# A change to a kernel

A Trainium2 kernel in raw Bass. Each change is traced through the code before it is run; then its result is given, and at the end why.

## The inputs

From the reference program:

~~~python
kernel_name = 'mk_vit_tower_postln_d1_tok_img256_r4_991035'
~~~

The reference program's inputs, by name, type and shape:

~~~text
x: float32 [16, 3, 128, 128]
L0_tok_conv_w: float32 [64, 3, 16, 16]
L0_tok_conv_b: float32 [64]
L0_tok_ln_w: float32 [64]
L0_tok_ln_b: float32 [64]
L0_tok_qkv_w: float32 [192, 64]
L0_tok_qkv_b: float32 [192]
L0_tok_proj_w: float32 [64, 64]
L0_tok_proj_b: float32 [64]
L0_tok_ff_w1: float32 [256, 64]
L0_tok_ff_b1: float32 [256]
L0_tok_ff_w2: float32 [64, 256]
L0_tok_ff_b2: float32 [64]
L0_attn_Wq: float32 [64, 64]
L0_attn_bq: float32 [64]
L0_attn_Wk: float32 [64, 64]
L0_attn_bk: float32 [64]
L0_attn_Wv: float32 [64, 64]
L0_attn_bv: float32 [64]
L0_attn_beta: float32 [2]
L0_ffn_ln1_w: float32 [64]
L0_ffn_ln2_w: float32 [64]
L0_ffn_wq: float32 [64, 64]
L0_ffn_wk: float32 [32, 64]
L0_ffn_wv: float32 [32, 64]
L0_ffn_wo: float32 [64, 64]
L0_ffn_router_w: float32 [8, 64]
L0_ffn_w1: float32 [8, 170, 64]
L0_ffn_w2: float32 [8, 64, 170]
L0_ffn_w3: float32 [8, 170, 64]
~~~

## The kernel

This version passes the check below. Parts that the changes do not touch are left out, as marked.

~~~python
import math
from contextlib import ExitStack
import concourse.bass as bass
from concourse import mybir
ALU = mybir.AluOpType
ACT = mybir.ActivationFunctionType
AX = mybir.AxisListType.X
F32 = mybir.dt.float32
F32R = mybir.dt.float32r
BF16 = mybir.dt.bfloat16
P = 128
B, C, IMG, PATCH = 16, 3, 128, 16
GRID = IMG // PATCH
N = GRID * GRID
D = 64
HALF = 64
COLS = B * N * D // P
HC = COLS // 2
# ... lines 19 to 24 left out
NE, HID = 8, 170
REST = HID - P
PER_REST = P // REST
RESTS = -(-NE // PER_REST)
CH = RESTS + NE
UPBUF = 3
def experts_of(chunk):
    if chunk < RESTS:
        return range(chunk * PER_REST, min((chunk + 1) * PER_REST, NE))
    return range(chunk - RESTS, chunk - RESTS + 1)
DOWN_AT = [D * n for n in range(CH + 1)]
EPS = 1e-5
EPS_RMS = 1e-6
XW = 2 * COLS + D
PAIR = 4 * HC
PACK_A = dict(ident=P, conv_b=1, centring=P, pos=N, ln_w=1, ln_b=1, ln2=1)
PACK_B = dict(ff1=FF, ff1_b=2, ff2=2 * D, ff2_b=1, wq=P, wk=P, wv=P, proj=P, bq=2, bk=1, bv=1, bp=1,
# ... lines 42 to 45 left out
PACK_D = dict(up=2 * CH * P)
PACK_E = dict(down=DOWN_AT[CH])
# ... lines 48 to 56 left out
def build(nc, x0, x1, pack_a, pack_b, pack_c, pack_d, pack_e, out):
    with ExitStack() as ctx:
# ... lines 59 to 61 left out
        def sem(name):
            if name not in made:
                made[name] = ctx.enter_context(nc.semaphore(name))
            return made[name]
        idle_bf = sb("idle_bf", [P, 512], BF16)
        PS = ctx.enter_context(nc.psum_tensor("PS", [P, 8, 512], F32))
# ... lines 68 to 70 left out
        up_w = sb("up_w", [P, 2 * CH * P])
        up_hi = sb("up_hi", [P, 2 * CH * P], F32R)
        up_lo = sb("up_lo", [P, 2 * CH * P], F32R)
        down_w = sb("down_w", [P, DOWN_AT[CH]])
        def a(name):
            return A[:, columns(PACK_A, name)]
        def b(name):
            return Bp[:, columns(PACK_B, name)]
# ... lines 79 to 81 left out
        shared_f = sb("shared_f", [P, 4 * COLS])
        shared_h = sb("shared_h", [P, CH * 2 * COLS])
        x0_sb = shared_x[:, 0:KCH // 2 * (PAIR + 2 * D)].rearrange("q (n c) -> q n c", n=KCH // 2)
        x1_sb = shared_x[:, KCH // 2 * (PAIR + 2 * D):KCH * XW].rearrange("q (n c) -> q n c", n=KCH // 2)
        kf = sb("kf", [P, COLS])
        emb = kf
        means = sb("means", [P, DOWN_AT[CH] // D])
        squares = sb("squares", [P, COLS])
        normed = sb("normed", [P, COLS])
# ... lines 91 to 100 left out
        h0 = sb("h0", [P, COLS])
        hidden = shared_f[:, :].rearrange("q (m s c) -> q m s c", m=2, s=2)
        f1 = sb("f1", [P, COLS])
        h2 = sb("h2", [P, COLS])
        h3 = sb("h3", [P, COLS])
        qf = sb("qf", [P, COLS])
# ... lines 107 to 111 left out
        shifted = sb("shifted", [P, 2, COLS])
        probs = sb("probs", [P, 2, COLS])
        attended = sb("attended", [P, COLS])
        bias = sb("bias", [P, N])
        q2_bias = sb("q2_bias", [P, 1])
        q2 = qf
        k2 = sb("k2", [P, COLS])
        v2 = sb("v2", [P, W8, D + 1])
        s2 = sb("s2", [P, COLS])
        on = s2[:, :].rearrange("q (w d) -> q w d", d=D)
        s2_top = sb("s2_top", [P, W8])
        s2_shift = sb("s2_shift", [P, COLS])
# ... lines 124 to 127 left out
        h4 = sb("h4", [P, COLS])
        h4n = kf
        h4f = h0
        rope = shared_f[:, :].rearrange("q (k c) -> q k c", k=4)
        kr = sb("kr", [P, COLS])
# ... lines 133 to 138 left out
        h5 = f1
        h45 = attended
# ... lines 141 to 145 left out
        gate = shared_f[:, 0:UPBUF * COLS].rearrange("q (k c) -> q k c", k=UPBUF)
        hh = shared_h[:, 0:CH * 2 * COLS].rearrange("q (c s t) -> q c s t", c=CH, s=2)
        small = {k: sb("r_" + k, [P, 8, NE]) for k in
                 ("logits", "shift", "silu_minus", "silu_plus", "over_plus", "minus_exp", "rank1", "below1", "others", "more", "rank2",
                  "below2", "below", "chosen", "weights")}
        few = {k: sb("r_" + k, [P, 8]) for k in
               ("top", "sum", "first_rank", "second", "second_rank", "total", "total_eps", "rtotal")}
        route_parts = sb("route_parts", [P, 4, 4, 2, 2 * NE])
# ... lines 154 to 159 stand in the diff
        total = k2
        h6 = kf
        out_sb = normed
        CONSTS = (1.0, EPS, EPS_RMS, EPS_RMS * EPS, -1.0)
        def const(value):
            n = CONSTS.index(value)
            return consts[:, n:n + 1]
        values_and_centring = Cp[:, columns(PACK_C, "av").start:columns(PACK_C, "centring").stop]
        def two_products(g, k):
            return PS[:, 4 * g + 2, :].rearrange("q (u k c) -> q u k c", u=2, k=2)[:, :, k]
        def tiles(t):
            return t[:, :].rearrange("q (t d) -> q t d", d=D)
        def half(t, g):
            return t[:, g * HC:(g + 1) * HC]
        def vo_part(h2, p, g):
            return vo[HALF * h2:HALF * h2 + HALF, p, 4 * g:4 * g + 4, :, h2, 0:HD]
        def vo3_part(h2, p, g):
            return vo3[HALF * h2:HALF * h2 + HALF, p, 4 * g:4 * g + 4, :, h2, 0:FHD]
# ... lines 178 to 189 stand in the diff
        ROUTE_AT = 6
        ROUTE_TURN = 2 * CH - 2
        CENTRED_BANKS = (6, 7)
        QKV_AT = (((0, 0), (1, 0), (4, 0)), ((1, 0), (5, HC), (5, 0)))
        FFN1_BANKS = (6, 1)
        block = ctx.enter_context(nc.Block())
        @block.sync
        def _(sp):
# ... lines 198 to 203 left out
            sp.dma_start(up_w[:, :], pack_d).then_inc(sem("up_w_loaded"), 16)
# ... lines 205 to 207 left out
            for g in range(2):
                sp.wait_ge(sem("out_normed"), g + 1)
                sp.dma_start(rows[0][:, 2 * g:2 * g + 2], tiles(out_sb).rearrange("q (u s) d -> q u s d", s=2)[:, 2 * g:2 * g + 2, 0])\
# ... lines 211 to 213 left out
        def _(pe):
            mm, tp = nc.tensor.matmul, nc.tensor.transpose
            ident = a("ident")
            def stay_awake(n, bank, cols=512):
                for _ in range(n):
                    mm(PS[:, bank, 0:cols], idle_bf[:, 0:P], idle_bf[:, 0:cols], start=True, stop=True)
            def conv_products(g, n):
                pe.wait_ge(sem(f"x_loaded{g}_{n}"), 16)
                piece = x1_sb if g else x0_sb
                for k in range(2):
                    for s in range(2):
                        m = mm(PS[HALF * s:HALF * s + HALF, 4 + g, 0:HC], x0_sb[:, n, PAIR + k * D:PAIR + (k + 1) * D],
# ... lines 226 to 232 stand in the diff
                    t = mm(PS[:, CENTRED_BANKS[g], (u % 2) * P:(u % 2 + 1) * P], emb[:, u * P:(u + 1) * P], a("centring"),
                           start=True, stop=True)
                t.then_inc(sem("emb_centred"), 1)
            def turn_embedding(g):
                pe.wait_ge(sem("ln0_normed"), g + 1)
                for u in (2 * g, 2 * g + 1):
                    t = tp(PS[:, 4 + g, (u % 2) * P:(u % 2 + 1) * P], normed[:, u * P:(u + 1) * P], ident)
                t.then_inc(sem("emb_turned"), 1)
# ... lines 241 to 252 left out
                        r = slice(HALF * s, HALF * s + HALF)
                        t = mm(PS[r, bank, 0:HC], b("ff2")[:, m * D:(m + 1) * D],
                               hidden[:, m, s, g * HC:(g + 1) * HC], start=(m == 0), stop=(m == 1))
                t.then_inc(sem(name + "_down"), 1)
            def values(src, w, wide, bank, g):
                for u in (2 * g, 2 * g + 1):
                    at = (u % 2) * 2 * wide
                    t = mm(PS[:, bank, at:at + 2 * wide], src[:, u * P:(u + 1) * P], w, start=True, stop=True)
# ... lines 261 to 267 stand in the diff
                values(f1, b("wv"), D, 4 + g, g).then_inc(sem("v1_mm"), 1)
            def scores1(w):
                if w % 4 == 0:
                    pe.wait_ge(sem("q1_act"), w // 4 + 1)
                    pe.wait_ge(sem("k1_act"), w // 4 + 1)
                    pe.wait_ge(sem("k1_dve"), 3 * (w // 4 + 1))
                if w >= 2:
                    pe.wait_ge(sem("att1_shifted"), w - 1)
# ... lines 276 to 301 left out
                               vo[:, of % 2, (w // 2) * 2 + s, ch].rearrange("q e d -> q (e d)"), start=True, stop=True)
                t.then_inc(sem("att1_mixed"), 1)
            def mixed_to_features(name, bank, g):
                pe.wait_ge(sem(name + "_divided"), g + 1)
                for k in range(2):
                    t = tp(PS[:, bank, k * P:(k + 1) * P], s2[:, (2 * g + k) * P:(2 * g + k + 1) * P], ident)
                t.then_inc(sem(name + "_back"), 1)
            def project1(g):
# ... lines 310 to 316 stand in the diff
            conv_products(0, 1)
            stay_awake(1, 3)
            conv_products(0, 2)
            stay_awake(2, 3, 256)
            pe.wait_ge(sem("pack_a_loaded"), 16)
            centre_embedding(0)
            conv_products(1, 0)
            conv_products(1, 1)
# ... lines 325 to 330 left out
            ffn_down("ffn1", 0, FFN1_BANKS[0])
# ... lines 332 to 339 left out
            ffn_down("ffn1", 1, FFN1_BANKS[1])
# ... lines 341 to 375 left out
            for g in range(2):
                pe.wait_ge(sem("q2_act"), g + 1)
                mm(PS[:, 4 * g, 0:HC].rearrange("q (w n) -> q w n", n=N), ident, bias[:, :].unsqueeze(1).to_broadcast([P, 4, N]),
# ... lines 379 to 415 left out
            def turned_pair(g, pair):
                pe.wait_ge(sem("h4f_ready"), g + 1)
                for n, name in enumerate(pair):
                    t = mm(PS[:, 1 + 4 * g + (pair[0] == "fq"), n * HC:(n + 1) * HC], c(name), half(h4f, g), start=True, stop=True)
# ... lines 420 to 459 left out
            def open3(g):
                pe.wait_ge(sem("h4_ready"), g + 1)
                mm(PS[:, 4 * g, 0:HC], ident, half(h4, g), start=True, stop=True, skip_group_check=True)
# ... lines 463 to 516 left out
            for n in range(2 * CH):
                g, ch = n // CH, n % CH
# ... lines 519 to 528 left out
                if n >= UPBUF:
                    pe.wait_ge(sem("hh_ready"), n - UPBUF + 1)
                moving = xf[:, g].rearrange("q s c -> q (s c)")
                for v in range(2):
                    at = (2 * ch + v) * P
                    up = PS[:, UP_BANKS[n % UPBUF][v], :]
                    mm(up, up_hi[:, at:at + P], moving, start=True, stop=False)
                    mm(up, up_lo[:, at:at + P], moving, start=False, stop=True).then_inc(sem("up_mm"), 1)
            def expert_down(e, bank, tok):
                pe.wait_ge(sem("hh_ready"), CH + RESTS + e + 1)
                ch = RESTS + e
                for s in range(2):
                    t = mm(PS[HALF * s:HALF * s + HALF, bank, tok], down_w[:, DOWN_AT[ch]:DOWN_AT[ch] + D], hh[:, ch, s, tok],
# ... lines 542 to 548 stand in the diff
                        t = mm(PS[HALF * s:HALF * s + HALF, REST_BANKS[g], tok], down_w[:, DOWN_AT[ch]:DOWN_AT[ch] + D], hh[:, ch, s, tok],
                               start=(ch == 0), stop=(ch == RESTS - 1))
                t.then_inc(sem("rest_mm"), 1)
            def spread_routes(e):
                rows = slice(4 * NE * (e % 4), 4 * NE * (e % 4 + 1))
                mm(PS[:, SPREAD_BANKS[e], :], pick[rows, e, :], route_rows[rows, :], start=True, stop=True)\
                    .then_inc(sem("routes_spread"), 1)
            def spread_rests(t, group):
                rows = slice(4 * NE * group, 4 * NE * (group + 1))
                mm(PS[0:PER_REST * REST, REST_SPREAD_BANKS[t], :], pick_rest[rows, t, :], route_rows[rows, :], start=True, stop=True)\
                    .then_inc(sem("rests_spread"), 1)
            def turn_total(g):
                pe.wait_ge(sem("total_ready"), g + 1)
                for u in (2 * g, 2 * g + 1):
                    t = tp(PS[:, FINAL_BANKS[g], (u % 2) * P:(u % 2 + 1) * P], total[:, u * P:(u + 1) * P], ident)
                t.then_inc(sem("total_turned"), 1)
# ... lines 565 to 599 stand in the diff
            pe.wait_ge(sem("expert_weighted"), 3)
# ... lines 601 to 606 stand in the diff
            turn_total(1)
        @block.scalar
        def _(act):
            f = nc.scalar.activation
            def bring_table(func):
                f(table_use[:, :], const(1.0), func)
            def roots(name, dst, factor, eps):
                for g in range(2):
                    act.wait_ge(sem(name + "_sq_sum"), g + 1)
                    f(dst[:, 4 * g:4 * g + 4], sq_sums[:, 4 * g:4 * g + 4], ACT.Sqrt, scale=factor, bias=const(eps))\
                        .then_inc(sem(name + "_std"), 1)
            def gelus(name, u_banks, g, between=None):
                act.wait_ge(sem(name + "_up"), g + 1)
                for m in range(2):
                    if m == 1 and between:
                        between()
# ... lines 623 to 635 stand in the diff
            f(std[:, 0:4], sq_sums[:, 0:4], ACT.Sqrt, scale=1.0 / D, bias=const(EPS)).then_inc(sem("ln0_std"), 1)
            bring_table(ACT.Gelu_apprx_tanh)
# ... lines 638 to 644 stand in the diff
                    t = f(q_groups[:, 4 * g:4 * g + 4, h, :], PS[:, QKV_AT[g][0][0], 0:HC].rearrange("q (w n) -> q w n", n=N), ACT.Identity,
                          scale=b("group_mask")[:, h:h + 1], bias=b("bq")[:, h:h + 1])
                t.then_inc(sem("q1_act"), 1)
            def last_slot1(g):
                act.wait_ge(sem("kf_ready"), g + 1)
                f(k_slots[:, 4 * g:4 * g + 4, SLOTS - 1, :], half(kf, g).rearrange("q (w n) -> q w n", n=N), ACT.Copy,
                  scale=b("slot_mask")[:, SLOTS - 1:SLOTS]).then_inc(sem("k1_act"), 1)
            def values1(g):
                act.wait_ge(sem("v1_mm"), g + 1)
                src = PS[HALF:P, 4 + g, 0:HC].rearrange("q (t c e d) -> q t c e d", t=4, c=4, e=2)
                for h2_ in range(2):
                    t = f(vo_part(h2_, 1, g), src[:, :, :, h2_, :], ACT.Copy)
                t.then_inc(sem("v1_act"), 1)
            queries1(0)
            last_slot1(0)
            act.wait_ge(sem("vo_set"), 3)
            values1(0)
# ... lines 662 to 668 stand in the diff
                if w >= 2:
                    act.wait_ge(sem("att1_mixed"), w - 1)
                f(probs[:, w % 2, :], PS[:, w % 2, :], ACT.Exp, scale=scale1).then_inc(sem("att1_probs"), 1)
                if w == 0:
                    queries1(1)
                if w == 1:
                    last_slot1(1)
                if w == 2:
                    values1(1)
            for g in range(2):
                act.wait_ge(sem("att1_back"), g + 1)
                f(half(attended, g), PS[:, g, 0:HC], ACT.Copy).then_inc(sem("att1_ready"), 1)
# ... lines 681 to 683 left out
            for g in range(2):
                act.wait_ge(sem("q2_mm"), g + 1)
                f(half(q2, g), PS[:, 4 * g, 0:HC], ACT.Identity, scale=float(D) ** -0.5, bias=q2_bias[:, :])\
# ... lines 687 to 692 left out
            for g in range(2):
                act.wait_ge(sem("ln1_in"), g + 1)
                f(half(squares, g), half(sum2, g), ACT.Square).then_inc(sem("ln1_squared"), 1)
                at = slice(4 * g, 4 * g + 4)
                act.wait_ge(sem("ln1_sq_sum"), g + 1)
                f(std_rms[:, at], sq_sums[:, at], ACT.Sqrt, scale=(1.0 + EPS_RMS) / D, bias=const(EPS_RMS * EPS))\
                    .then_inc(sem("rms1_std"), 1)
            for g in range(2):
                act.wait_ge(sem("h4_turned"), g + 1)
                f(half(h4f, g), PS[:, 4 * g, 0:HC], ACT.Copy, scale=c("ln1")).then_inc(sem("h4f_ready"), 1)
                if g == 0:
                    bring_table(ACT.Exp)
            for g in range(2):
                act.wait_ge(sem("kr_ready"), g + 1)
                for h in range(2):
                    t = f(k3_heads[:, 4 * g:4 * g + 4, h, :], half(kr, g).rearrange("q (w n) -> q w n", n=N),
                          ACT.Copy, scale=c("fhead_mask")[:, h:h + 1])
                t.then_inc(sem("k3_ready"), 1)
            scale3 = float(FHD) ** -0.5
            def values3(g):
                act.wait_ge(sem("v3_mm"), g + 1)
                for h2_ in range(2):
                    for p in range(2):
                        src = PS[HALF * p:HALF * (p + 1), 3 + 4 * g, 0:P].rearrange(
                            "q (t c d) -> q t c d", t=4, c=FKV)
                        t = f(vo3_part(h2_, p, g), src, ACT.Copy)
# ... lines 719 to 724 left out
            def attended_copy3(g):
                act.wait_ge(sem("att3_back"), g + 1)
                f(half(attended3, g), PS[:, 3 + 4 * g, 0:HC], ACT.Copy).then_inc(sem("att3_ready"), 1)
            def squares3(g):
                act.wait_ge(sem("fo_mm"), g + 1)
                f(half(squares, g), PS[:, 4 * g, 0:HC], ACT.Square, scale=float(D) ** -0.5).then_inc(sem("rms2_squared"), 1)
            def high_part(g):
                act.wait_ge(sem("rms2_normed"), g + 1)
                f(parts[:, 4 * g:4 * g + 4, 0, :].bitcast(F32R), tiles(h5n)[:, 4 * g:4 * g + 4], ACT.Copy)\
                    .then_inc(sem("high_ready"), 1)
            def turned_copy(g):
                act.wait_ge(sem("parts_turned"), g + 1)
                f(xf[:, g, 1, :], PS[:, TURNED_BANKS[1][g], 0:HC], ACT.Copy).then_inc(sem("xf_ready1"), 1)
# ... lines 738 to 751 left out
            for n in range(2 * CH):
                act.wait_ge(sem("up_mm"), 2 * n + 1)
                if n >= UPBUF:
                    act.wait_ge(sem("hh_ready"), n - UPBUF + 1)
                f(gate[:, n % UPBUF, :], PS[:, UP_BANKS[n % UPBUF][0], :], ACT.Silu).then_inc(sem("gated"), 1)
# ... lines 757 to 759 left out
                    turned_copy(1)
                if n == ROUTE_AT + 2:
                    act.wait_ge(sem("logits_read"), 1)
                    f(small["silu_plus"][:, :, :], small["shift"][:, :, :], ACT.Silu, scale=-1.0, bias=const(1.0))\
                        .then_inc(sem("router_silu"), 1)
                if n == ROUTE_AT + 3:
                    f(small["silu_minus"][:, :, :], small["shift"][:, :, :], ACT.Silu, bias=const(-1.0))\
                        .then_inc(sem("router_silu"), 1)
# ... lines 768 to 773 stand in the diff
                    act.wait_ge(sem("expert_weighted"), e - 3)
                f(spread_w[:, e % 4, :], PS[:, SPREAD_BANKS[e], :], ACT.Copy).then_inc(sem("routes_out"), 1)
            for g in range(2):
                if g == 0:
                    bring_table(ACT.Sqrt)
                act.wait_ge(sem("h6_ready"), g + 1)
                f(half(squares, g), half(h6, g), ACT.Square).then_inc(sem("lnf_squared"), 1)
            roots("lnf", std, 1.0 / D, EPS)
            rows = out.rearrange("(s u p) n d -> s (p n) u d", s=2, p=2)
            for g in range(2):
                act.wait_ge(sem("out_normed"), g + 1)
                act.dma_start(rows[1][:, 2 * g:2 * g + 2], tiles(out_sb).rearrange("q (u s) d -> q u s d", s=2)[:, 2 * g:2 * g + 2, 1])\
                    .then_inc(sem("stored"), 16)
# ... lines 787 to 796 stand in the diff
            for h2_ in range(2):
                pool.wait_ge(sem("vo_set"), h2_ + 1)
                g_.memset(vo[HALF * h2_:HALF * h2_ + HALF, :, :, :, h2_, HD:HD + 1], 1.0).then_inc(sem("vo_set"), 1)
            pool.wait_ge(sem("vo_set"), 3)
            g_.memset(vo3[:, :, :, :, :, :], 0.0).then_inc(sem("vo_set"), 1)
            for h2_ in range(2):
                pool.wait_ge(sem("vo_set"), h2_ + 4)
                g_.memset(vo3[HALF * h2_:HALF * h2_ + HALF, :, :, :, h2_, FHD:FHD + 1], 1.0).then_inc(sem("vo_set"), 1)
            pool.wait_ge(sem("vo_set"), 6)
            pool.wait_ge(sem("ln0_sq_sum"), 2)
            g_.tensor_scalar(std[:, 4:8], sq_sums[:, 4:8], 1.0 / D, EPS, ALU.mult, ALU.add).then_inc(sem("variance"), 1)
            pool.wait_ge(sem("variance"), 1)
            g_.tensor_tensor(rstd[:, 4:8], std[:, 4:8], minus_half[:, 4:8], ALU.pow).then_inc(sem("ln0_rstd"), 1)
            pool.wait_ge(sem("pack_a_loaded"), 16)
            pool.wait_ge(sem("pack_c_loaded"), 16)
            g_.tensor_scalar(router_s[:, :], c("router"), a("ln2"), None, ALU.mult).then_inc(sem("router_made"), 1)
            pool.wait_ge(sem("router_made"), 1)
            g_.tensor_copy(router_parts[:, 0], router_s[:, :]).then_inc(sem("router_made"), 1)
            pool.wait_ge(sem("router_made"), 2)
            g_.tensor_tensor(router_parts[:, 1], router_s[:, :], router_parts[:, 0].bitcast(F32),
                             ALU.subtract).then_inc(sem("router_made"), 1)
            g_.tensor_copy(causal_bf[:, :].rearrange("q (t n) -> q t n", t=4),
                           c("causal").unsqueeze(1).to_broadcast([P, 4, 2 * N])).then_inc(sem("masks_made"), 1)
            g_.tensor_copy(ident_bf[:, :], a("ident")).then_inc(sem("masks_made"), 1)
            pool.wait_ge(sem("ln1_sq_sum"), 2)
            g_.tensor_scalar(std[:, :], sq_sums[:, :], 1.0 / D, EPS, ALU.mult, ALU.add).then_inc(sem("variance"), 1)
            pool.wait_ge(sem("variance"), 2)
            g_.tensor_tensor(rstd[:, :], std[:, :], minus_half[:, :], ALU.pow).then_inc(sem("ln1_rstd"), 2)
            for g in range(2):
                pool.wait_ge(sem("rope_q"), g + 1)
                g_.tensor_tensor(half(q3, g), half(rope[:, 2], g), half(rope[:, 3], g), ALU.add).then_inc(sem("q3_ready"), 1)
            for g in range(2):
                at = slice(4 * g, 4 * g + 4)
                pool.wait_ge(sem("rms2_sq_sum"), g + 1)
                g_.tensor_scalar(std_rms[:, at], sq_sums[:, at], EPS_RMS, None, ALU.add).then_inc(sem("variance"), 1)
                pool.wait_ge(sem("variance"), 3 + g)
                g_.tensor_tensor(rstd_rms[:, at], std_rms[:, at], minus_half[:, at], ALU.pow).then_inc(sem("rms2_rstd"), 1)
            g_.tensor_copy(pick_rest[:, :, :].rearrange("k t (n j) -> k (t n) j", n=PER_REST),
                           c("pick_rest").unsqueeze(2).to_broadcast([P, 2 * RESTS * PER_REST, REST]))
            g_.tensor_copy(pick[:, :, :].rearrange("k e (s d) -> k e s d", d=D),
                           c("pick").rearrange("k (e s) -> k e s", s=2).unsqueeze(3).to_broadcast([P, NE, 2, D]))\
                .then_inc(sem("masks_made"), 1)
            def pair(dst, x0, x1, op):
                return g_.tensor_tensor(small[dst][:, :, :], small[x0][:, :, :], x1, op)
# ... lines 841 to 849 left out
            pair("minus_exp", "silu_minus", small["over_plus"][:, :, :], ALU.mult).then_inc(helped, 1)
# ... lines 851 to 853 left out
            pair("below2", "rank2", spread("second_rank"), ALU.subtract).then_inc(helped, 1)
            pool.wait_ge(helped, 4)
            pair("below", "below1", small["below2"][:, :, :], ALU.mult).then_inc(helped, 1)
            pool.wait_ge(routed, 13)
            pair("weights", "chosen", spread("rtotal"), ALU.mult).then_inc(helped, 1)
            routes = small["weights"][:, :, :].rearrange("q (u s) e -> q u (s e)", s=2)
            pool.wait_ge(helped, 6)
            four = routes.unsqueeze(2).to_broadcast([P, 4, 4, 2 * NE])
# ... lines 862 to 867 stand in the diff
            sum_pair(0, 1)
            pool.wait_ge(sem("expert_weighted"), 4)
            sum_pair(2, 3)
            pool.wait_ge(sem("pairs_summed"), 2)
            sum_pair(0, 2)
            pool.wait_ge(sem("pairs_summed"), 3)
            pool.wait_ge(sem("experts_summed"), 1)
            sum_pair(0, 4)
        @block.vector
        def _(ve):
            v = nc.vector
            def block_sums(name, w, n):
                v.reduce_sum(means[:, 0:n], w.rearrange("q (n d) -> q n d", d=D), AX).then_inc(sem(name + "_sum"), 1)
            def less_means(name, w, n):
                blocks = w.rearrange("q (n d) -> q n d", d=D)
                ve.wait_ge(sem(name + "_sum"), 1)
                return v.scalar_tensor_tensor(out=blocks, in0=means[:, 0:n].unsqueeze(2).to_broadcast([P, n, D]),
                                              scalar=-1.0 / D, in1=blocks, op0=ALU.mult, op1=ALU.add)
# ... lines 886 to 888 left out
            def sum_squares(name, g):
                ve.wait_ge(sem(name + "_squared"), g + 1)
                v.reduce_sum(sq_sums[:, 4 * g:4 * g + 4], tiles(squares)[:, 4 * g:4 * g + 4], AX)\
                    .then_inc(sem(name + "_sq_sum"), 1)
            def invert(name, g, dst, src):
                ts = slice(4 * g, 4 * g + 4)
                ve.wait_ge(sem(name + "_std"), g + 1)
                v.reciprocal(dst[:, ts], src[:, ts]).then_inc(sem(name + "_rstd"), 1)
            def scale(name, g, dst, src, by):
                ts = slice(4 * g, 4 * g + 4)
                ve.wait_ge(sem(name + "_rstd"), g + 1)
                return v.tensor_tensor(tiles(dst)[:, ts], tiles(src)[:, ts], by[:, ts].unsqueeze(2).to_broadcast([P, 4, D]),
                                       ALU.mult)
            def normalised0(g):
                ts = slice(4 * g, 4 * g + 4)
                ve.wait_ge(sem("ln0_rstd"), g + 1)
                v.tensor_tensor(tiles(normed)[:, ts], PS[:, CENTRED_BANKS[g], 0:HC].rearrange("q (t d) -> q t d", d=D),
                                rstd[:, ts].unsqueeze(2).to_broadcast([P, 4, D]), ALU.mult).then_inc(sem("ln0_normed"), 1)
            def place0(g):
                ve.wait_ge(sem("emb_turned"), g + 1)
                v.scalar_tensor_tensor(out=half(h0, g).rearrange("q (w n) -> q w n", n=N),
                                       in0=PS[:, 4 + g, 0:HC].rearrange("q (w n) -> q w n", n=N), scalar=a("ln_w"),
                                       in1=pos_b[:, :].unsqueeze(1).to_broadcast([P, W8 // 2, N]),
                                       op0=ALU.mult, op1=ALU.add).then_inc(sem("ffn1_in"), 1)
# ... lines 913 to 916 left out
            def make_bias():
                v.tensor_scalar(q2_bias[:, :], c("abq"), float(D) ** -0.5, None, ALU.mult)
                v.tensor_scalar(bias[:, :], c("cosines")[:, N:2 * N], c("beta")[:, 1:2], None, ALU.mult)\
                    .then_inc(sem("bias_made"), 1)
                ve.wait_ge(sem("bias_made"), 1)
                v.scalar_tensor_tensor(out=bias[:, :], in0=c("cosines")[:, 0:N], scalar=c("beta")[:, 0:1], in1=bias[:, :],
                                       op0=ALU.mult, op1=ALU.add).then_inc(sem("bias_made"), 1)
            def keys1(g):
# ... lines 925 to 928 left out
                v.tensor_scalar(half(kf, g), PS[:, bank, at:at + HC], b("bk"), None, ALU.add).then_inc(sem("kf_ready"), 1)
            def first_slots1(g, slots):
                ve.wait_ge(sem("kf_ready"), g + 1)
                for h in slots:
                    t = v.tensor_scalar(k_slots[:, 4 * g:4 * g + 4, h, :], half(kf, g).rearrange("q (w n) -> q w n", n=N),
                                        b("slot_mask")[:, h:h + 1], None, ALU.mult)
# ... lines 935 to 941 left out
            def shift(name, rows, n):
# ... lines 943 to 946 left out
                v.reduce_max(tops, rows, AX).then_inc(sem(name + "_top"), 1)
# ... lines 948 to 951 left out
            def divide(name, bank, g, heads, size):
# ... lines 953 to 957 left out
                v.tensor_tensor(on[:, 4 * g:4 * g + 4, :].rearrange("q w (h d) -> q w h d", h=heads), mix[:, :, :, 0:size],
                                rec.unsqueeze(3).to_broadcast([P, 4, heads, size]), ALU.mult)\
                    .then_inc(sem(name + "_divided"), 1)
            ve.wait_ge(sem("pack_a_loaded"), 16)
            v.tensor_scalar(pos_b[:, :], a("pos"), a("ln_b"), None, ALU.add).then_inc(sem("pos_b_made"), 1)
            sum_squares("ln0", 0)
            invert("ln0", 0, rstd, std)
# ... lines 965 to 971 stand in the diff
            ve.wait_ge(sem("proj_bv"), 1)
            v.tensor_tensor(proj_bias[:, :], PS[:, 2, 0:1], b("bp"), ALU.add).then_inc(sem("proj_bias_made"), 1)
            normalised0(1)
            keys1(0)
            place0(1)
            first_slots1(0, range(3))
            for w in range(W8):
# ... lines 979 to 996 left out
            v.tensor_scalar(up_hi[:, :], up_w[:, :], a("ln2"), None, ALU.mult).then_inc(sem("up_high"), 1)
# ... lines 998 to 1000 left out
            for g in range(2):
                ve.wait_ge(sem("proj_mm"), g + 1)
                v.scalar_tensor_tensor(out=half(h2, g), in0=PS[:, 2 + g, 0:HC], scalar=proj_bias[:, 0:1],
                                       in1=half(h0, g), op0=ALU.add, op1=ALU.add).then_inc(sem("ffn2_in"), 1)
                up = slice(g * CH * P, (g + 1) * CH * P)
                v.scalar_tensor_tensor(out=up_lo[:, up], in0=up_w[:, up], scalar=a("ln2"), in1=up_hi[:, up].bitcast(F32),
                                       op0=ALU.mult, op1=ALU.subtract).then_inc(sem("up_split"), 1)
            ve.wait_ge(sem("v2_centred"), 2)
            ve.wait_ge(sem("down_w_loaded"), 16)
            block_sums("down", down_w[:, :], DOWN_AT[CH] // D)
            for g in range(2):
                ve.wait_ge(sem("ffn2_down"), g + 1)
                v.scalar_tensor_tensor(out=half(h3, g), in0=PS[:, 6 + g, 0:HC], scalar=b("ff2_b"),
                                       in1=half(h2, g), op0=ALU.add, op1=ALU.add).then_inc(sem("h3_ready"), 1)
            for g in range(2):
                ve.wait_ge(sem("k2_mm"), g + 1)
                v.tensor_scalar(half(k2, g), PS[:, 4 * g + 1, 0:HC], c("abk"), None, ALU.add).then_inc(sem("k2_dve"), 1)
            for g in range(2):
                ts = slice(4 * g, 4 * g + 4)
                rows = PS[:, 4 * g, 0:HC].rearrange("q (w n) -> q w n", n=N)
                ve.wait_ge(sem("att2_scores"), g + 1)
                v.reduce_max(s2_top[:, ts], rows, AX).then_inc(sem("att2_top"), 1)
                ve.wait_ge(sem("att2_top"), g + 1)
                v.tensor_tensor(tiles(s2_shift)[:, ts], rows, s2_top[:, ts].unsqueeze(2).to_broadcast([P, 4, N]),
                                ALU.subtract).then_inc(sem("att2_shifted"), 1)
            for g in range(2):
                ve.wait_ge(sem("v2_mm"), g + 1)
                v.tensor_tensor(v2[:, 4 * g:4 * g + 4, 0:D].rearrange("q (u s) d -> q u s d", s=2),
                                two_products(g, 0).rearrange("q u (s d) -> q u s d", s=2),
                                c("abv").unsqueeze(1).unsqueeze(1).to_broadcast([P, 2, 2, D]), ALU.add).then_inc(sem("v2_ready"), 1)
            def divide2(g):
                ts = slice(4 * g, 4 * g + 4)
                mixed2 = PS[:, 4 * g + 3, 0:4 * (D + 1)].rearrange("q (t d) -> q t d", d=D + 1)
                ve.wait_ge(sem("att2_mixed"), g + 1)
                v.reciprocal(r2[:, ts], mixed2[:, :, D]).then_inc(sem("att2_recip"), 1)
                ve.wait_ge(sem("att2_recip"), g + 1)
                v.tensor_tensor(tiles(o2)[:, ts], mixed2[:, :, 0:D], r2[:, ts].unsqueeze(2).to_broadcast([P, 4, D]),
                                ALU.mult).then_inc(sem("o2_ready"), 1)
            def residual2(g):
                ve.wait_ge(sem("o2_ready"), g + 1)
                v.tensor_tensor(half(sum2, g).rearrange("q (u c) -> q u c", u=2), two_products(g, 1),
                                half(o2, g).rearrange("q (u c) -> q u c", u=2), ALU.add).then_inc(sem("ln1_in"), 1)
# ... lines 1043 to 1055 left out
            for g in range(2):
                cols = slice(g * HC, (g + 1) * HC)
                for n in range(4):
                    ve.wait_ge(sem("qk3_mm"), 2 * g + n // 2 + 1)
                    t = v.tensor_tensor(rope[:, n, cols].rearrange("q (w n) -> q w n", n=N),
                                        PS[:, 1 + 4 * g + n // 2, (n % 2) * HC:(n % 2 + 1) * HC].rearrange(
                                            "q (w n) -> q w n", n=N),
                                        sin if n % 2 else cos, ALU.mult)
                    if n == 1:
                        t.then_inc(sem("rope_k"), 1)
                        ve.wait_ge(sem("rope_k"), g + 1)
                        v.tensor_tensor(half(kr, g), rope[:, 0, cols], rope[:, 1, cols], ALU.add).then_inc(sem("kr_ready"), 1)
# ... lines 1068 to 1071 left out
            def normalised(g):
                ts = slice(4 * g, 4 * g + 4)
                ve.wait_ge(sem("rms2_rstd"), g + 1)
                v.tensor_tensor(tiles(h5n)[:, ts], PS[:, 4 * g, 0:HC].rearrange("q (t d) -> q t d", d=D),
                                rstd_rms[:, ts].unsqueeze(2).to_broadcast([P, 4, D]), ALU.mult).then_inc(sem("rms2_normed"), 1)
            def low_part(g):
                ts = slice(4 * g, 4 * g + 4)
                ve.wait_ge(sem("high_ready"), g + 1)
                v.tensor_tensor(parts[:, ts, 1, :], tiles(h5n)[:, ts], parts[:, ts, 0, :], ALU.subtract)\
# ... lines 1081 to 1084 left out
            def residual(g):
                v.tensor_tensor(half(h45, g), PS[:, 4 * g, 0:HC], half(h4, g), ALU.add).then_inc(sem("h45_ready"), 1)
# ... lines 1087 to 1093 left out
            less_means("down", down_w[:, :], DOWN_AT[CH] // D).then_inc(sem("down_centred"), 1)
# ... lines 1095 to 1108 left out
            def top_of(dst, src):
                return v.reduce_max(few[dst][:, :], small[src][:, :, :], AX)
            def sum_of(dst, src):
                return v.reduce_sum(few[dst][:, :], small[src][:, :, :], AX)
            for n in range(2 * CH):
                g, ch = n // CH, n % CH
                ve.wait_ge(sem("gated"), n + 1)
                ve.wait_ge(sem("up_mm"), 2 * n + 2)
                v.tensor_tensor(hh[:, ch, :, g * HC:(g + 1) * HC], PS[:, UP_BANKS[n % UPBUF][1], :].rearrange("q (s c) -> q s c", s=2),
                                gate[:, n % UPBUF, :].rearrange("q (s c) -> q s c", s=2), ALU.mult).then_inc(sem("hh_ready"), 1)
# ... lines 1119 to 1125 left out
                if n == ROUTE_AT:
                    ve.wait_ge(sem("logits_mm"), 1)
                    v.reduce_sum(small["logits"][:, :, :], logit_parts, AX).then_inc(sem("logits_made"), 1)
# ... lines 1129 to 1131 left out
                if n == ROUTE_AT + 2:
                    ve.wait_ge(sem("logits_read"), 1)
                    v.scalar_tensor_tensor(out=small["rank1"][:, :, :], in0=small["shift"][:, :, :], scalar=0.0, in1=rank,
                                           op0=ALU.is_equal, op1=ALU.mult).then_inc(routed, 1)
# ... lines 1136 to 1141 left out
                if n == ROUTE_AT + 5:
                    ve.wait_ge(helped, 2)
                    v.scalar_tensor_tensor(out=small["others"][:, :, :], in0=small["below1"][:, :, :], scalar=0.0,
                                           in1=small["minus_exp"][:, :, :], op0=ALU.is_lt, op1=ALU.mult).then_inc(routed, 1)
                if n == ROUTE_AT + 6:
                    ve.wait_ge(routed, 5)
                    v.tensor_reduce(few["second"][:, :], small["others"][:, :, :], AX, ALU.min).then_inc(routed, 1)
                if n == ROUTE_AT + 7:
                    ve.wait_ge(helped, 3)
                    v.scalar_tensor_tensor(out=small["rank2"][:, :, :], in0=small["more"][:, :, :], scalar=0.0, in1=rank,
                                           op0=ALU.is_equal, op1=ALU.mult).then_inc(routed, 1)
# ... lines 1153 to 1156 left out
                if n == ROUTE_AT + 9:
                    ve.wait_ge(helped, 5)
                    v.scalar_tensor_tensor(out=small["chosen"][:, :, :], in0=small["below"][:, :, :], scalar=0.0,
                                           in1=small["minus_exp"][:, :, :], op0=ALU.is_equal, op1=ALU.mult).then_inc(routed, 1)
                    ve.wait_ge(routed, 10)
                    sum_of("total", "chosen").then_inc(routed, 1)
                if n == ROUTE_AT + 10:
                    ve.wait_ge(routed, 11)
                    v.scalar_tensor_tensor(out=few["total_eps"][:, :], in0=few["sum"][:, :], scalar=1e-9, in1=few["total"][:, :],
                                           op0=ALU.mult, op1=ALU.add).then_inc(routed, 1)
                    ve.wait_ge(routed, 12)
                    v.reciprocal(few["rtotal"][:, :], few["total_eps"][:, :]).then_inc(routed, 1)
# ... lines 1169 to 1196 stand in the diff
            ve.wait_ge(sem("expert_weighted"), NE)
            v.tensor_tensor(summed[:, :], product[:, 6], product[:, 7], ALU.add).then_inc(sem("experts_summed"), 1)
            ve.wait_ge(sem("experts_summed"), 2)
            ve.wait_ge(sem("pairs_summed"), 4)
            v.tensor_tensor(summed[:, :], summed[:, :], product[:, 0], ALU.add).then_inc(sem("experts_summed"), 1)
            ve.wait_ge(sem("experts_summed"), 3)
            def total_of(g):
                ve.wait_ge(sem("rest_mm"), g + 1)
                v.tensor_tensor(half(total, g), half(PS[:, REST_BANKS[g], :], g), half(summed, g), ALU.add)\
# ... lines 1206 to 1212 stand in the diff
            residual_of(0)
            residual_of(1)
            for g in range(2):
                sum_squares("lnf", g)
            for g in range(2):
                invert("lnf", g, rstd, std)
                ts = slice(4 * g, 4 * g + 4)
                ve.wait_ge(sem("lnf_rstd"), g + 1)
                v.tensor_tensor(tiles(out_sb)[:, ts], tiles(h6)[:, ts],
                                rstd[:, ts].unsqueeze(2).to_broadcast([P, 4, D]), ALU.mult).then_inc(sem("out_normed"), 1)
def layouts(np, t):
# ... lines 1224 to 1246 left out
    pixels = w("x").reshape(2, W8, C, GRID, 2, PATCH // 2, GRID, PATCH).transpose(2, 4, 5, 7, 0, 1, 3, 6).reshape(KCH, P, 2 * COLS)
# ... lines 1248 to 1254 left out
    pack_b = pack(PACK_B, dict(
        ff1=both(w("L0_tok_ff_w1").T), ff1_b=w("L0_tok_ff_b1").reshape(2, P).T,
        ff2=w("L0_tok_ff_w2").T.reshape(2, P, D).transpose(1, 0, 2).reshape(P, 2 * D), ff2_b=col(w("L0_tok_ff_b2")),
# ... lines 1258 to 1290 left out
    up = np.zeros((CH, 2, P, D), np.float32)
    down = np.zeros((P, DOWN_AT[CH]), np.float32)
    w2 = w("L0_ffn_w2").transpose(0, 2, 1)
    for ch in range(CH):
        for n, ex in enumerate(experts_of(ch)):
            rows, part = (slice(n * REST, (n + 1) * REST), slice(P, HID)) if ch < RESTS else (slice(0, P), slice(0, P))
# ... lines 1297 to 1299 left out
    pack_d = np.ascontiguousarray(both(up.reshape(2 * CH * P, D).T))
# ... lines 1301 to 1316 left out
~~~

## The check

Each version is built for the chip and then run in the instruction-level simulator with its race detector on. The run must end, and the outputs must be finite and agree with the reference within bounds. A version can fail by a data race, a semaphore race, a deadlock, NaN or inf, wrong values, a read of memory that it has not written, or a refusal by the build. The simulator fills memory that was never written with NaN and refuses most reads of bytes that still belong to an earlier tile.

## Change 1, to the kernel above

~~~diff
--- before.py
+++ after.py
@@ -154,6 +154,7 @@
         route_rows = sb("route_rows", [P, COLS], F32R)
         pick = sb("pick", [P, NE, P], F32R)
         pick_rest = sb("pick_rest", [P, 2 * RESTS, PER_REST * REST], F32R)
+        rest_spread = (shared_f[:, UPBUF * COLS:(UPBUF + 1) * COLS], up_w[:, 4 * COLS:5 * COLS])
         spread_w = up_w[:, 0:4 * COLS].rearrange("q (k c) -> q k c", k=4)
         product = shared_x[:, 0:NE * COLS].rearrange("q (e c) -> q e c", e=NE)
         summed = s2
@@ -178,12 +179,12 @@
         SCORE_BANKS = (6, 2)
         TURNED_BANKS = ((1, 4), (3, 7))
         UP_BANKS = ((2, 6), (1, 3), (0, 5))
-        DOWN_BANKS = (4, 7, 1, 3, 4, 7, 1, 3)
-        REST_SPREAD_BANKS = (1, 3, 2, 6, 2, 6)
+        DOWN_BANKS = (2, 6, 0, 5, 1, 3, 0, 5)
+        REST_SPREAD_BANKS = (0, 5, 1, 3, 1, 3)
         LOGITS_BANK = 4
         ROUTED_BANK = 7
-        SPREAD_BANKS = (0, 5, 0, 5, 2, 6, 2, 6)
-        FINAL_BANKS = (0, 5)
+        SPREAD_BANKS = (7, 4, 7, 4, 2, 6, 2, 6)
+        FINAL_BANKS = (2, 6)
         REST_BANKS = (4, 7)
         HIGH_AFTER = 1
         PARTS_AT = 5
@@ -226,7 +227,7 @@
                                piece[:, n, (2 * k + s) * HC:(2 * k + s + 1) * HC],
                                start=(n == 0 and k == 0), stop=(n == KCH // 2 - 1 and k == 1))
                 if n == KCH // 2 - 1:
-                    m.then_inc(sem(f"conv_summed{g}"), 1)
+                    m.then_inc(sem("conv_summed"), 1)
             def centre_embedding(g):
                 pe.wait_ge(sem(f"emb_ready{g}"), 1)
                 for u in (2 * g, 2 * g + 1):
@@ -261,7 +262,7 @@
                 return t
             def queries_keys1(g):
                 (q_bank, q_at), (k_bank, k_at), _ = QKV_AT[g]
-                pe.wait_ge(sem(f"f1_ready{g}"), 1)
+                pe.wait_ge(sem("f1_ready"), g + 1)
                 mm(PS[:, q_bank, q_at:q_at + HC], b("wq"), half(f1, g), start=True, stop=True).then_inc(sem("q1_mm"), 1)
                 mm(PS[:, k_bank, k_at:k_at + HC], b("wk"), half(f1, g), start=True, stop=True).then_inc(sem("k1_mm"), 1)
             def values1(g):
@@ -310,7 +311,7 @@
                 pe.wait_ge(sem("att1_ready"), g + 1)
                 mm(PS[:, 2 + g, 0:HC], b("proj"), half(attended, g),
                    start=True, stop=True).then_inc(sem("proj_mm"), 1)
-            pe.wait_ge(sem("idle_made"), 1)
+            pe.wait_ge(sem("set_up"), 1)
             stay_awake(7, 3)
             conv_products(0, 0)
             stay_awake(1, 3)
@@ -542,7 +543,6 @@
                            start=True, stop=True)
                 t.then_inc(sem("down_mm"), 1)
             def rests_down(g):
-                pe.wait_ge(sem("expert_weighted"), 5 + g)
                 tok = slice(g * HC, (g + 1) * HC)
                 for ch in range(RESTS):
                     for s in range(2):
@@ -565,35 +565,34 @@
             pe.wait_ge(sem("route_rows_made"), 1)
             pe.wait_ge(sem("masks_made"), 3)
             pe.wait_ge(sem("hh_ready"), 2 * CH - 2)
-            spread_rests(0, 0)
-            spread_rests(1, 1)
-            pe.wait_ge(sem("hh_ready"), 2 * CH - 1)
+            spread_rests(4, 0)
+            spread_rests(5, 1)
             spread_routes(0)
             spread_routes(1)
+            pe.wait_ge(sem("hh_ready"), 2 * CH - 1)
+            spread_rests(0, 2)
+            spread_rests(1, 3)
             pe.wait_ge(sem("down_centred"), 1)
             every = slice(0, COLS)
             expert_down(0, DOWN_BANKS[0], every)
+            pe.wait_ge(sem("rests_out"), 2)
+            spread_rests(2, 0)
+            spread_rests(3, 1)
             pe.wait_ge(sem("hh_ready"), 2 * CH)
-            spread_rests(2, 2)
-            spread_rests(3, 3)
             expert_down(1, DOWN_BANKS[1], every)
-            pe.wait_ge(sem("rest_weighted"), 1)
-            expert_down(2, DOWN_BANKS[2], every)
             pe.wait_ge(sem("routes_out"), 2)
             spread_routes(2)
             spread_routes(3)
-            pe.wait_ge(sem("rest_weighted"), 4)
-            spread_rests(4, 0)
-            spread_rests(5, 1)
+            pe.wait_ge(sem("rest_weighted"), 1)
+            expert_down(2, DOWN_BANKS[2], every)
+            pe.wait_ge(sem("rest_weighted"), 2)
             expert_down(3, DOWN_BANKS[3], every)
-            pe.wait_ge(sem("expert_weighted"), 1)
-            expert_down(4, DOWN_BANKS[4], every)
-            pe.wait_ge(sem("rest_weighted"), 6)
+            pe.wait_ge(sem("expert_weighted"), 2)
             spread_routes(4)
             spread_routes(5)
-            pe.wait_ge(sem("expert_weighted"), 2)
+            pe.wait_ge(sem("rest_weighted"), 4)
+            expert_down(4, DOWN_BANKS[4], every)
             expert_down(5, DOWN_BANKS[5], every)
-            pe.wait_ge(sem("routes_out"), 4)
             pe.wait_ge(sem("routes_out"), 6)
             spread_routes(6)
             spread_routes(7)
@@ -601,6 +600,7 @@
             expert_down(6, DOWN_BANKS[6], every)
             pe.wait_ge(sem("expert_weighted"), 4)
             expert_down(7, DOWN_BANKS[7], every)
+            pe.wait_ge(sem("rests_weighted"), 2)
             rests_down(0)
             rests_down(1)
             turn_total(0)
@@ -623,13 +623,13 @@
                     f(hidden[:, m, :, g * HC:(g + 1) * HC],
                       PS[:, u_banks[g]:u_banks[g] + 2, m * HC:(m + 1) * HC],
                       ACT.Gelu_apprx_tanh, bias=b("ff1_b")[:, m:m + 1]).then_inc(sem(name + "_gelu"), 1)
-            act.wait_ge(sem("consts_made"), 1)
+            act.wait_ge(sem("set_up"), 2)
             bring_table(ACT.Sqrt)
             def squares0(g):
                 act.wait_ge(sem("emb_centred"), g + 1)
                 f(half(squares, g), PS[:, CENTRED_BANKS[g], 0:HC], ACT.Square).then_inc(sem("ln0_squared"), 1)
             act.wait_ge(sem("pack_a_loaded"), 16)
-            act.wait_ge(sem("conv_summed0"), 1)
+            act.wait_ge(sem("conv_summed"), 1)
             f(half(emb, 0), PS[:, 4, 0:HC], ACT.Identity, bias=a("conv_b")).then_inc(sem("emb_ready0"), 1)
             squares0(0)
             act.wait_ge(sem("ln0_sq_sum"), 1)
@@ -638,7 +638,7 @@
             act.wait_ge(sem("pack_b_loaded"), 16)
             gelus("ffn1", (0, 2), 0, lambda: squares0(1))
             act.wait_ge(sem("ffn1_down"), 1)
-            f(half(f1, 0), PS[:, FFN1_BANKS[0], 0:HC], ACT.Identity, bias=b("ff2_b")).then_inc(sem("f1_ready0"), 1)
+            f(half(f1, 0), PS[:, FFN1_BANKS[0], 0:HC], ACT.Identity, bias=b("ff2_b")).then_inc(sem("f1_ready"), 1)
             def queries1(g):
                 act.wait_ge(sem("q1_mm"), g + 1)
                 for h in range(2):
@@ -662,7 +662,7 @@
             gelus("ffn1", (0, 2), 1)
             bring_table(ACT.Exp)
             act.wait_ge(sem("ffn1_down"), 2)
-            f(half(f1, 1), PS[:, FFN1_BANKS[1], 0:HC], ACT.Identity, bias=b("ff2_b")).then_inc(sem("f1_ready1"), 1)
+            f(half(f1, 1), PS[:, FFN1_BANKS[1], 0:HC], ACT.Identity, bias=b("ff2_b")).then_inc(sem("f1_ready"), 1)
             scale1 = float(HD) ** -0.5
             for w in range(W8):
                 act.wait_ge(sem("att1_turned"), w + 1)
@@ -768,6 +768,10 @@
                 if n == ROUTE_TURN - 1:
                     act.wait_ge(sem("routes_turned"), 1)
                     f(route_rows[:, :], PS[:, ROUTED_BANK, :], ACT.Copy).then_inc(sem("route_rows_made"), 1)
+            for t in (4, 5):
+                used = REST * len(experts_of(t // 2))
+                act.wait_ge(sem("rests_spread"), t - 3)
+                f(rest_spread[t - 4][0:used], PS[0:used, REST_SPREAD_BANKS[t], :], ACT.Copy).then_inc(sem("rests_out"), 1)
             for e in range(NE):
                 act.wait_ge(sem("routes_spread"), e + 1)
                 if e >= 4:
@@ -787,10 +791,10 @@
         @block.gpsimd
         def _(pool):
             g_ = nc.gpsimd
-            g_.memset(idle_bf[:, :], 0.0).then_inc(sem("idle_made"), 1)
+            g_.memset(idle_bf[:, :], 0.0).then_inc(sem("set_up"), 1)
             for n, value in enumerate(CONSTS):
                 t = g_.memset(consts[:, n:n + 1], value)
-            t.then_inc(sem("consts_made"), 1)
+            t.then_inc(sem("set_up"), 1)
             g_.memset(minus_half[:, :], -0.5)
             g_.memset(v2[:, :, D:D + 1], 1.0)
             g_.memset(vo[:, :, :, :, :, :], 0.0).then_inc(sem("vo_set"), 1)
@@ -862,6 +866,11 @@
             g_.tensor_copy(route_parts[:, :, :, 0, :].bitcast(F32R), four).then_inc(helped, 1)
             pool.wait_ge(helped, 7)
             g_.tensor_tensor(route_parts[:, :, :, 1, :], four, route_parts[:, :, :, 0, :], ALU.subtract).then_inc(sem("route_split"), 1)
+            for t in (4, 5):
+                used = REST * len(experts_of(t // 2))
+                pool.wait_ge(sem("rests_out"), t - 3)
+                g_.tensor_tensor(hh[0:used, t // 2, t % 2, :], hh[0:used, t // 2, t % 2, :], rest_spread[t - 4][0:used], ALU.mult)\
+                    .then_inc(sem("rests_weighted"), 1)
             def sum_pair(dst, other):
                 g_.tensor_tensor(product[:, dst], product[:, dst], product[:, other], ALU.add).then_inc(sem("pairs_summed"), 1)
             pool.wait_ge(sem("expert_weighted"), 2)
@@ -965,7 +974,7 @@
             normalised0(0)
             ve.wait_ge(sem("pos_b_made"), 1)
             place0(0)
-            ve.wait_ge(sem("conv_summed1"), 1)
+            ve.wait_ge(sem("conv_summed"), 2)
             v.tensor_scalar(half(emb, 1), PS[:, 5, 0:HC], a("conv_b"), None, ALU.add).then_inc(sem("emb_ready1"), 1)
             sum_squares("ln0", 1)
             ve.wait_ge(sem("pack_b_loaded"), 16)
@@ -1169,28 +1178,28 @@
                 if n in (ROUTE_AT + 11, ROUTE_AT + 12):
                     g = n - ROUTE_AT - 11
                     ts = slice(4 * g, 4 * g + 4)
-                    v.reduce_sum(means[:, ts], tiles(h45)[:, ts], AX).then_inc(sem("h45_sum"), 1)
+                    v.reduce_sum(means[:, ts], tiles(h45)[:, ts], AX).then_inc(sem("h45_step"), 1)
                 if n in (ROUTE_AT + 13, ROUTE_AT + 14):
                     g = n - ROUTE_AT - 13
                     ts = slice(4 * g, 4 * g + 4)
-                    ve.wait_ge(sem("h45_sum"), g + 1)
+                    ve.wait_ge(sem("h45_step"), g + 1)
                     v.scalar_tensor_tensor(out=tiles(h45)[:, ts], in0=means[:, ts].unsqueeze(2).to_broadcast([P, 4, D]),
-                                           scalar=-1.0 / D, in1=tiles(h45)[:, ts], op0=ALU.mult, op1=ALU.add).then_inc(sem("h45_centred"), 1)
+                                           scalar=-1.0 / D, in1=tiles(h45)[:, ts], op0=ALU.mult, op1=ALU.add).then_inc(sem("h45_step"), 1)
             def weight_rest(t):
                 used = REST * len(experts_of(t // 2))
-                ve.wait_ge(sem("rests_spread"), t + 1)
+                ve.wait_ge(sem("rests_spread"), t + 3)
                 v.tensor_tensor(hh[0:used, t // 2, t % 2, :], PS[0:used, REST_SPREAD_BANKS[t], :], hh[0:used, t // 2, t % 2, :], ALU.mult)\
                     .then_inc(sem("rest_weighted"), 1)
-            for t in range(4):
-                weight_rest(t)
+            weight_rest(0)
+            weight_rest(1)
             for e in range(NE):
                 ve.wait_ge(sem("down_mm"), e + 1)
                 ve.wait_ge(sem("routes_out"), e + 1)
                 v.tensor_tensor(product[:, e], PS[:, DOWN_BANKS[e], :], spread_w[:, e % 4], ALU.mult)\
                     .then_inc(sem("expert_weighted"), 1)
-                if e == 1:
-                    weight_rest(4)
-                    weight_rest(5)
+                if e == 0:
+                    weight_rest(2)
+                    weight_rest(3)
                 if e == 5:
                     ve.wait_ge(sem("expert_weighted"), 6)
                     v.tensor_tensor(product[:, 4], product[:, 4], product[:, 5], ALU.add).then_inc(sem("experts_summed"), 1)
@@ -1206,7 +1215,7 @@
                     .then_inc(sem("total_ready"), 1)
             def residual_of(g):
                 ve.wait_ge(sem("total_turned"), g + 1)
-                ve.wait_ge(sem("h45_centred"), g + 1)
+                ve.wait_ge(sem("h45_step"), g + 3)
                 v.tensor_tensor(half(h6, g), PS[:, FINAL_BANKS[g], 0:HC], half(h45, g), ALU.add).then_inc(sem("h6_ready"), 1)
             total_of(0)
             total_of(1)
~~~

### Trace

1. The diff, in order.
- New `rest_spread`: `shared_f` columns 1536:2048 and `up_w` columns 2048:2560.
- Bank tables: `DOWN_BANKS`, `REST_SPREAD_BANKS`, `SPREAD_BANKS`, `FINAL_BANKS`.
- PE: `conv_summed0/1` become `conv_summed`, `f1_ready0/1` become `f1_ready`, `idle_made` becomes `set_up`. `rests_down` loses its wait on `expert_weighted`. The expert tail is reordered, with new waits on `rests_out` and `rests_weighted`.
- ACT: waits renamed; copies for t=4,5 from PSUM to `rest_spread`, incrementing `rests_out`.
- Pool: `set_up` increments; multiplies hh chunk 2 by `rest_spread`, incrementing `rests_weighted`.
- DVE: `conv_summed` at 2, `h45_step` for sum and centre, `weight_rest` threshold t+3, and t=4,5 gone from DVE.

2. Constants. HID=170 gives REST=42, PER_REST=3, RESTS=3, CH=11, 2*CH=22. COLS=512. ROUTE_AT=6, ROUTE_TURN=20. For t=4,5, `experts_of(2)` is experts 6 and 7, so used=84.

3. Merged semaphores. `set_up`: both increments are on Pool, idle_bf first and the fifth constant second. PE needs 1, ACT needs 2. The Trainium skill calls the GpSimd queue strict FIFO per Q7 core, and completion needs all eight cores. `conv_summed` rises on PE for g=0 then g=1, and matmuls complete in program order. `f1_ready` rises on ACT for g=0, then g=1. `h45_step` rises on DVE at n=17,18,19,20 to 1,2,3,4; waits are 1,2 for the centring and 3,4 in `residual_of`. One engine raises each, in the order the waits expect.

4. `rests_spread` counts. PE issues t=4,5,0,1,2,3, giving 1..6. ACT waits t-3 = 1,2. DVE waits t+3 = 3,4,5,6 for t=0..3. Every threshold matches its product.

5. New storage. `gate` covers `shared_f` 0:1536, so 1536:2048 is outside it; `rope` used it earlier, before q3 was made. `up_w` has 2816 columns, and `spread_w` takes 0:2048, so 2048:2560 is separate. Its last printed readers are the `up_split` instructions, which precede the up products. ACT may read PSUM and Pool touches only SBUF here, so the operands are legal. ACT writes rows 0:84 and Pool reads rows 0:84 after `rests_out`.

6. Groups. t=0 now uses group 2, t=2 group 0. `four` broadcasts the same routes into four copies, so `route_rows` carries the same data in each group of 32 rows. Whether `pick_rest` is filled in all four groups for each t is decided in the left-out layout lines. No finding is taken from that.

7. Banks at the start of the tail. UP_BANKS by n%3: n=19 uses (1,3), n=20 uses (0,5), n=21 uses (2,6). The first bank of each pair is read by ACT's Silu, the second by DVE.
- `hh_ready` >= 20: n=19 finished, so banks 1 and 3 are free for t=4,5.
- Banks 7 and 4 for routes 0,1: bank 7 was read into `route_rows`, covered by `route_rows_made`; bank 4's logits were read by DVE at n=6, before the counted hh work.
- `hh_ready` >= 21: n=20 finished, so banks 0 and 5 are free for t=0,1.

8. Next PE line: `pe.wait_ge(sem("down_centred"), 1)`, then `expert_down(0, DOWN_BANKS[0], every)`, where DOWN_BANKS[0] is now 2. Is bank 2 free? Product n=21 was written there by PE, and ACT reads it with `f(gate[:, n % UPBUF, :], PS[:, UP_BANKS[n % UPBUF][0], :], ACT.Silu)`, incrementing `gated` to 22. DVE consumes that before raising `hh_ready` to 22.
 - The wait inside `expert_down(0)` is `hh_ready` >= 11+3+0+1 = 15, weaker than 21.
 - `hh_ready` = 21 needs `gated` >= 21 only, which is Silu n=20.
 - `down_centred` comes from `less_means` on DVE, ahead of its up loop, so it says nothing about n=21.
 - `route_rows_made` is raised by ACT at n=19, before Silu n=21.
 - `hh_ready` >= 22 stands after `expert_down(0)`, and so does `rests_out` >= 2, which ACT raises after its whole loop.
 Nothing therefore orders ACT's read of bank 2 before PE's write.

9. Is that a real overlap or already ordered by PE itself? PE order only puts up(21) before `expert_down(0)`. Silu n=21 runs on ACT once `up_mm` reaches 43, after Silu n=20. DVE's multiply n=20 runs beside Silu n=21, both released by Silu n=20, so PE can pass 21 while ACT is still on bank 2. The new product covers all 128 partitions and 512 columns with start=True. The Trainium skill says that a TensorE write with a ScalarE read on one bank and quadrant at once is a collision, and that colliding reads mostly return wrong data. In the old code bank 4 served here, and banks 2 and 6 came only after `hh_ready` >= 22.

10. Remaining reuse, briefly. down(1) in bank 6 follows `hh_ready` 22. t=2,3 in banks 1,3 follow `rests_out` 2. Routes 2,3 in 7,4 follow `routes_out` 2. down(2), down(3) in 0,5 follow `rest_weighted` 1,2. Routes 4,5 in 2,6 follow `expert_weighted` 2. down(4), down(5) in 1,3 follow `rest_weighted` 4. Routes 6,7 follow `routes_out` 6; down(6), down(7) follow `expert_weighted` 3,4. `rests_down` in 4,7 is after `routes_out` 6. Final banks 2,6 follow `total_ready`, itself behind all weighting. These close.

11. Cycles. DVE weights t=0,1 with PE having reached rests_spread 4, then e=0 needs down(0) and `routes_out` 1; ACT's copies for t=4,5 need only PE's first two. t=2,3 need `rests_out` 2, which is independent of DVE's weighting. No circle appears. Dropping `expert_weighted` from `rests_down` is covered by `routes_out` 6, since down products no longer use banks 4 and 7; `rests_weighted` and `rest_weighted` 4 cover the hh rows it reads.

12. Weighing. The merged semaphores, counts and other bank handovers hold. The `pick_rest` content is an unseen risk of wrong values. The unordered pair on bank 2, PE's `expert_down(0)` against ACT's Silu n=21, stands on every schedule as a missing order, so the race detector is expected to report it first.

Verdict before the run: it fails with a data race (chance of passing: 9 in 100).

### Result

The version failed with a data race.

~~~text
PsumBankConflict: PSUM bank conflict (core 0): PE WRITE(PS) and the earlier Activation READ(PS) both use PSUM bank 2, partitions 0-31, and nothing orders them: the earlier instruction is Activation instruction #99 and engine PE is only synchronized with Activation instructions through #98.
Prior Instruction I-977 : ACT Activation wait:S[hh_ready]>=19 out=[dt.float32@shared_f_set:[[2048, 128], [1, 512]]] in=[dt.float32@PS_set+1024:[[4096, 128], [1, 512]], 0, 1, 0] func=ActivationFunctionType.Silu  update:S[gated]++1
Current Instruction I-708 :  PE Matmult wait:S[hh_ready]>=15 out=[dt.float32@PS_set+1024:[[4096, 64], [1, 512]]] in=[dt.float32@shared_h_set+3072:[[11264, 128], [1, 512]], dt.float32@down_w_set+192:[[704, 128], [1, 64]]] start_tensor_calc=True stop_tensor_calc=True tile_size=(128, 64) tile_position=(0, 0) 
~~~

## Trying a fix

Step 8 already found this fault. The message's Activation instruction #99 is Silu n=21, waiting `hh_ready` >= 19; the PE Matmult, waiting `hh_ready` >= 15, is `expert_down(0)` writing `DOWN_BANKS[0]`, now bank 2. Only that Silu reads bank 2, so PE needs `gated` at `2 * CH`.

~~~diff
--- before.py
+++ after.py
@@ -575,4 +575,5 @@
             pe.wait_ge(sem("down_centred"), 1)
             every = slice(0, COLS)
+            pe.wait_ge(sem("gated"), 2 * CH)
             expert_down(0, DOWN_BANKS[0], every)
             pe.wait_ge(sem("rests_out"), 2)
~~~

ACT alone raises `gated`, once per Silu, so 22 means that Silu n=21 has left bank 2. No circle arises: that Silu needs only up products and `hh_ready` 19, both ahead of this point. Bank 6 still waits for `hh_ready` 22. The other bank handovers recount correctly. What remains is whether the left-out layout of `pick_rest` serves the changed row groups, and the new shared semaphore `set_up`; both look likelier sound than not. Chance of passing: 77 in 100.

The patched version passed the check.

The pass confirms that PE's wait for `gated` 22 orders the reported pair; the patched version was not run on a chip. It cures the fault and adds no wait for DVE's last multiply. It gives up `expert_down(0)` running beside Silu n=21. "Only that Silu reads bank 2" is too narrow: Silus n=0, 3, ..., 21 do. "once per Silu" omits that the router Silus raise `router_silu`. The forecast left the `pick_rest` layout open as unseen.

## Why change 1 failed

The deciding rule is on the Trainium skill's PSUM page: TensorE writing and ScalarE reading one bank and quadrant at once raise `PSUM_COLLISION`, and colliding reads mostly return wrong data. A chip is therefore exposed to harm whenever the two overlap. Before the change `DOWN_BANKS[0]` was 4, outside `UP_BANKS`, so the wait for `hh_ready` 21 was enough there, and bank 2 was first reused after the wait for 22.

The trace in hindsight. The forecast was right. Steps 8 and 9 decided it, naming the bank, both instructions and the weak waits of 15 and 21. Step 6's words "`four` broadcasts the same routes into four copies, so `route_rows` carries the same data in each group of 32 rows" fit the printed shape of `route_parts`, but the turn into `ROUTED_BANK` is left out, so they rest partly on unseen lines. Step 10's other bank handovers and step 11's absence of a cycle are supported by the pass of the patched version in the simulator. That pass also answers the `pick_rest` doubt of step 12: the values agreed with the reference.

To carry over. When a change permutes a PSUM bank table, check for each new first user of a bank that the waits before it cover the last access to that bank by every other engine. The final Silu and the final multiply are on different engines and use different banks, so each bank needs the wait that covers its own reader.
